# A change to a kernel

A Trainium2 kernel in raw Bass. Each change is traced through the code before it is run; then its result is given, and at the end why.

## The inputs

From the reference program:

~~~python
kernel_name = 'mk_early_fusion_d2_tok_img1024_r4_4190af'
~~~

The reference program's inputs, by name, type and shape:

~~~text
x: float32 [16, 3, 96, 96]
txt: float32 [16, 77, 256]
L0_tok_W: float32 [768, 256]
L0_tok_b: float32 [256]
L0_tok_cls_token: float32 [1, 1, 256]
L0_attn_Wqkv: float32 [256, 768]
L0_attn_bqkv: float32 [768]
L0_attn_Wproj: float32 [256, 256]
L0_attn_bproj: float32 [256]
L0_ffn_W1: float32 [8, 256, 1024]
L0_ffn_b1: float32 [8, 1024]
L0_ffn_W2: float32 [8, 1024, 256]
L0_ffn_b2: float32 [8, 256]
L0_ffn_Wr: float32 [256, 8]
L0_ffn_br: float32 [8]
L1_attn_qkv_w: float32 [256, 256]
L1_attn_temp: float32 [16, 1]
L1_attn_out_w: float32 [256, 256]
L1_attn_out_b: float32 [256]
L1_ffn_weight: float32 [256, 256]
L1_ffn_bias: float32 [256]
L1_ffn_so_conv_w: float32 [64, 4]
L1_ffn_so_conv_b: float32 [64]
L1_ffn_so_gamma: float32 [64]
L1_ffn_so_beta: float32 [64]
L1_ffn_so_lin_w: float32 [256, 64]
L1_ffn_so_lin_b: float32 [256]
L1_ffn_si_conv_w: float32 [64, 4]
L1_ffn_si_conv_b: float32 [64]
L1_ffn_si_gamma: float32 [64]
L1_ffn_si_beta: float32 [64]
L1_ffn_si_lin_w: float32 [256, 64]
L1_ffn_si_lin_b: float32 [256]
~~~

## The kernel

This version passes the check below. Parts that the changes do not touch are left out, as marked.

~~~python
from contextlib import ExitStack
import concourse.bass as bass
from concourse import mybir
F32 = mybir.dt.float32
BF16 = mybir.dt.bfloat16
ALU = mybir.AluOpType
ACT = mybir.ActivationFunctionType
AX = mybir.AxisListType
B = 16
T = 114
NP = 36
C = 256
KT = C // 128
PK = 768 // 128
GB = 4
G = B // GB
GT = GB * T
NH, HD = 16, 16
HQ = 4
NQ = NH // HQ
# ... lines 21 to 35 left out
def early_fusion(nc: bass.Bass, patches, h_base, tok_w, wkv, wq, bkv, bq, wproj, bproj, mask4, ident,
                 w1, b1, w2, b2, wr, br, route_consts, tssa_w, temp, head_of, head_to, out_w, out_b,
                 conv_col, conv_mask, conv_b, gamma, beta, lin_w, lin_b, ffn_w, ffn_bias, out):
    with ExitStack() as ctx:
        def sb(name, shape, dt=F32):
            return ctx.enter_context(nc.sbuf_tensor(name, shape, dt))
        def sem(name):
            return ctx.enter_context(nc.semaphore(name))
        bank = [ctx.enter_context(nc.psum_tensor(f"bank{i}", [128, 512], F32)) for i in range(8)]
        x_rows = nc.dram_tensor("x_rows", (B * T + 128, ROW), F32, kind="Internal").ap()
        h_rows = nc.dram_tensor("h_rows", (B * T + 128, C), F32, kind="Internal").ap()
        H = sb("h", [T, B, C])
        ID = sb("identity", [128, 128])
        EP = sb("eps", [128, 1])
        ONE = sb("ones_row", [1, 128])
        XN = sb("x_normed", [T, GB, C])
        XT = sb("x_normed_T", [128, KT, GT])
        ST = sb("ln_stats", [T, B, 6])
        MV = sb("ln_mean_var", [T, B, 2])
        SD = sb("ln_std", [T, B])
        RS = sb("ln_rstd", [T, B])
        h_loaded = sem("h_loaded")
        consts_loaded = sem("consts_loaded")
        const_set = sem("const_set")
        waited = sem("waited")
        def finish_norm(stage):
            stats_made, std_made, aggregated = (sem(f"{stage}_{n}") for n in ("stats", "std", "aggr"))
            def on_vector(dve):
                for b in range(B):
                    ins = dve.bn_aggr(MV[:, b, :], ST[:, b, :])
                ins.then_inc(aggregated, 1)
                dve.wait_ge(std_made, 1)
                dve.reciprocal(RS[:, :], SD[:, :]).then_inc(stats_made, 1)
                dve.wait_ge(stats_made, 1)
            def on_scalar(act):
                act.wait_ge(aggregated, 1)
                act.activation(SD[:, :], MV[:, :, 1], ACT.Sqrt, bias=EP[0:T, :]).then_inc(std_made, 1)
            return on_vector, on_scalar
        with ExitStack() as p1:
            PT = p1.enter_context(nc.sbuf_tensor("patches_T", [128, GB // 2, PK, 128], F32))
            TW = p1.enter_context(nc.sbuf_tensor("tok_w", [128, PK, C], F32))
            patches_loaded, tok_w_loaded = sem("patches_loaded"), sem("tok_w_loaded")
            tok_in_psum, tok_added = sem("tok_in_psum"), sem("tok_added")
            with nc.Block() as block:
                @block.sync
                def _(sp):
                    sp.dma_start(TW[:], tok_w).then_inc(tok_w_loaded, 16)
                    sp.dma_start(H[:], h_base).then_inc(h_loaded, 16)
                    sp.dma_start(ID[:], ident).then_inc(consts_loaded, 16)
                    sp.dma_start(PT[:], patches[0]).then_inc(patches_loaded, 16)
                    with sp.Fori(1, G) as g:
                        sp.wait_ge(tok_in_psum, g * 2)
                        sp.dma_start(PT[:], patches[bass.ds(g, 1)].rearrange("a p q k m -> (a p) q k m")).then_inc(patches_loaded, 16)
                @block.tensor
                def _(pe):
                    pe.wait_ge(tok_w_loaded, 16)
                    with pe.Fori(0, G) as g:
                        pe.wait_ge(patches_loaded, g * 16 + 16)
                        for q in range(2):
                            pe.wait_ge(tok_added, g * GB + 2 * q + 1)
                            for k in range(PK):
                                mm = pe.matmul(bank[q][:, 0:C], PT[:, q, k, :], TW[:, k, :], start=k == 0, stop=k == PK - 1)
                            mm.then_inc(tok_in_psum, 1)
                @block.vector
                def _(dve):
# ... lines 101 to 103 left out
                    with dve.Fori(0, G) as g:
                        for q in range(2):
                            dve.wait_ge(tok_in_psum, g * 2 + q + 1)
                            for j in range(2):
                                b = g * GB + 2 * q + j
                                rows = H[0:NP + 1, bass.ds(b, 1), :].rearrange("p a c -> p (a c)")
                                dve.tensor_tensor(rows, bank[q][64 * j:64 * j + NP + 1, 0:C], rows, ALU.add).then_inc(tok_added, 1)
                        dve.wait_ge(tok_added, g * GB + GB + 3)
                        for j in range(GB):
                            b = g * GB + j
                            dve.bn_stats(ST[:, bass.ds(b, 1), :].rearrange("p a c -> p (a c)"),
                                         H[:, bass.ds(b, 1), :].rearrange("p a c -> p (a c)")).then_inc(const_set, 1)
                    dve.wait_ge(const_set, B)
        def after(eng, signal, value):
            eng.wait_ge(signal, value)
            eng.sem_inc(waited, 1)
        def normalise(dve, g, xn_ready):
            for j in range(GB):
                b = g * GB + j
                dve.tensor_scalar(XN[:, j, :], H[:, bass.ds(b, 1), :].rearrange("p a c -> p (a c)"),
                                  MV[:, bass.ds(b, 1), 0], RS[:, bass.ds(b, 1)],
                                  ALU.subtract, ALU.mult).then_inc(xn_ready, 1)
        def row(t, b):
            return t[:, bass.ds(b, 1), :].rearrange("p a c -> p (a c)")
        with ExitStack() as p2:
            def psb(name, shape, dt=F32):
                return p2.enter_context(nc.sbuf_tensor(name, shape, dt))
            WKV = psb("wkv", [128, KT, NH * 32])
            WQ = psb("wq", [128, KT, NH * 32])
            BKV = psb("bkv", [128, NH])
            BQ = psb("bq", [128, NH])
            WP = psb("wproj", [128, KT, C])
            BP = psb("bproj", [T, C])
# ... lines 137 to 145 stand in the diff
            YT = psb("y_T", [128, 2, GT])
# ... lines 147 to 180 stand in the diff
                    def move_probs(g, q, b):
                        n = 4 * q + b
# ... lines 183 to 223 stand in the diff
                        s = bank[b][0:T, 0:GT].rearrange("p (h s) -> p h s", h=HQ)
                        dve.tensor_reduce(MX[:, b, :], s, AX.X, ALU.max).then_inc(max_made, 1)
                        if q >= 2:
                            dve.wait_ge(pT_in_psum, g * 16 + 4 * (q - 2) + b + 1)
                        dve.wait_ge(max_made, n)
                        dve.tensor_tensor(PR[:, q % 2, b, :].rearrange("p (h s) -> p h s", h=HQ), s,
                                          MX[:, b, :].rearrange("p (h a) -> p h a", a=1).to_broadcast([T, HQ, T]),
                                          ALU.subtract).then_inc(s_shifted, 1)
                    def norm_y(g, q):
# ... lines 233 to 277 stand in the diff
                            for b in range(GB):
                                mm = pe.matmul(bank[b][0:T, h * T:h * T + T], Q[32 * b:32 * b + HD, r:r + T],
# ... lines 280 to 358 stand in the diff
            XG = psb("moe_rows", [T, B, ROW])
            KEEPB = psb("kept_bf", [T, E, B], BF16)
            W1 = psb("w1", [128, 2, KT, HID])
            W2 = psb("w2", [128, 2, HT, C])
            B1 = psb("b1", [128, 2, HT])
            RC = psb("route_consts", [128, RCOLS])
            IDX = psb("token_of_slot", [128, E, NBLK], I32)
            TB = psb("expert_counts", [1, 3 * E], I32)
            iota1, thr, pidx, pad, negpad, bidx, reset, tri = (RC[:, a:b] for a, b in zip(RAT[:-1], RAT[1:]))
            wld = [sem(f"experts_loaded{i}") for i in range(2)]
            def load_expert(sp, e, s):
                for dst, src in ((W1[:, s], w1), (W2[:, s], w2), (B1[:, s], b1)):
                    src = src[e] if isinstance(e, int) else src[bass.ds(e, 1)]
                    if not isinstance(e, int):
                        src = src.rearrange("a p k n -> (a p) k n") if len(src.shape) == 4 else src.rearrange("a p k -> (a p) k")
                    sp.dma_start(dst, src).then_inc(wld[s], 16)
            with ExitStack() as p3a:
                def psb(name, shape, dt=F32):
                    return p3a.enter_context(nc.sbuf_tensor(name, shape, dt))
                WR = psb("wr", [128, KT, E])
                BR = psb("br", [E, 1])
                B2 = psb("b2", [E, C])
                LT = psb("logits_T", [E, GT])
                LG = psb("logits", [T, GB, E])
                M8 = psb("logits_sorted", [T, GB, E])
                KEEP = psb("kept", [T, GB, E])
                EX = psb("gate_exp", [T, GB, E])
                SM = psb("gate_sum", [T, GB])
                GT8 = psb("gates", [T, GB, E])
                GTT = psb("gates_T", [E, GT])
                ZR = psb("zero_rows", [128, ROW])
                ld = sem("router_loaded")
                xn_ready, xnT_in_psum, xnT_ready = sem("m_xn"), sem("m_xnT_psum"), sem("m_xnT")
                lT_in_psum, lT_ready, l_in_psum = sem("lT_psum"), sem("lT"), sem("l_psum")
                gate, gate_exp, gT_in_psum, gT_ready = sem("gate"), sem("gate_exp_made"), sem("gT_psum"), sem("gT")
                bias_in_psum, bias_added = sem("b2_psum"), sem("b2_added")
                x_copied, zeros_set, rows_stored = sem("x_copied"), sem("zeros_set"), sem("rows_stored")
                on_vector, on_scalar = finish_norm("ln2")
                with nc.Block() as block:
                    @block.sync
                    def _(sp):
                        for dst, src in ((WR, wr), (BR, br), (B2, b2), (RC, route_consts)):
                            sp.dma_start(dst[:], src).then_inc(ld, 16)
# ... lines 402 to 406 left out
                        with sp.Fori(0, G) as g:
                            four = bass.ds(g * GB, GB)
# ... lines 409 to 411 left out
                            sp.wait_ge(bias_added, g * GB + 2 * GB)
                            sp.dma_start(h_rows[0:B * T, :].rearrange("(b t) c -> t b c", t=T)[:, four, :], H[:, four, :]).then_inc(rows_stored, 16)
                        sp.wait_ge(rows_stored, 16 * (2 + 2 * G))
                    @block.gpsimd
                    def _(pool):
                        pool.memset(ZR[:], 0.0).then_inc(zeros_set, 1)
                        with pool.Fori(0, G) as g:
                            after(pool, xn_ready, g * GB + GB)
                            pool.tensor_copy(XG[:, bass.ds(g * GB, GB), 0:C], XN[:]).then_inc(x_copied, 1)
                    @block.scalar
                    def _(act):
                        on_scalar(act)
                        act.wait_ge(ld, 64)
                        with act.Fori(0, G) as g:
                            for k in range(KT):
                                act.wait_ge(xnT_in_psum, g * KT + k + 1)
                                act.activation(XT[:, k, :], bank[4 + k][:, 0:GT], ACT.Copy).then_inc(xnT_ready, 1)
                            act.wait_ge(lT_in_psum, g + 1)
                            act.activation(LT[:], bank[0][0:E, 0:GT], ACT.Identity, bias=BR[:]).then_inc(lT_ready, 1)
# ... lines 431 to 433 left out
                            act.activation(GTT[:], bank[2][0:E, 0:GT], ACT.Copy).then_inc(gT_ready, 1)
                    @block.vector
                    def _(dve):
                        on_vector(dve)
                        dve.sem_inc(bias_added, GB)
                        with dve.Fori(0, G) as g:
                            four = bass.ds(g * GB, GB)
                            normalise(dve, g, xn_ready)
                            dve.wait_ge(l_in_psum, g + 1)
                            dve.tensor_copy(LG[:], bank[1][0:T, 0:GB * E].rearrange("p (b e) -> p b e", e=E)).then_inc(gate, 1)
                            after(dve, gate, g * 7 + 1)
# ... lines 445 to 448 left out
                            second = M8[:, :, 1:2].to_broadcast([T, GB, E])
                            dve.tensor_tensor(KEEPB[:, :, four].rearrange("p e b -> p b e"), LG[:], second, ALU.is_ge)
                            dve.tensor_tensor(KEEP[:], LG[:], second, ALU.is_ge)
                            dve.tensor_tensor(EX[:], LG[:], M8[:, :, 0:1].to_broadcast([T, GB, E]), ALU.subtract).then_inc(gate, 1)
                            dve.wait_ge(gate_exp, g + 1)
                            dve.tensor_tensor(EX[:], EX[:], KEEP[:], ALU.mult).then_inc(gate, 1)
                            dve.wait_ge(gate, g * 7 + 4)
                            dve.tensor_reduce(SM[:], EX[:], AX.X, ALU.add).then_inc(gate, 1)
# ... lines 457 to 459 left out
                            inv = SM[:].rearrange("p (b a) -> p b a", a=1).to_broadcast([T, GB, E])
                            dve.tensor_tensor(XG[:, four, C:C + E], EX[:], inv, ALU.mult)
                            dve.tensor_tensor(GT8[:], EX[:], inv, ALU.mult).then_inc(gate, 1)
                            for j in range(GB):
                                b = g * GB + j
                                dve.wait_ge(bias_in_psum, g * GB + j + 1)
                                dve.tensor_tensor(row(H, b), bank[3 + 4 * (j % 2)][0:T, 0:C], row(H, b), ALU.add).then_inc(bias_added, 1)
                            dve.wait_ge(x_copied, g + 1)
                        dve.wait_ge(gate, 7 * G)
                        dve.wait_ge(bias_added, B + GB)
                    @block.tensor
                    def _(pe):
                        pe.wait_ge(ld, 64)
                        with pe.Fori(0, G) as g:
                            pe.wait_ge(xn_ready, g * GB + GB)
                            for k in range(KT):
                                for b in range(GB):
                                    mm = pe.transpose(bank[4 + k][:, b * T:b * T + T], XN[:, b, k * 128:k * 128 + 128], ID[0:T, 0:T])
                                mm.then_inc(xnT_in_psum, 1)
                            pe.wait_ge(xnT_ready, g * KT + KT)
                            for k in range(KT):
                                mm = pe.matmul(bank[0][0:E, 0:GT], WR[:, k, :], XT[:, k, :], start=k == 0, stop=k == KT - 1)
                            mm.then_inc(lT_in_psum, 1)
                            after(pe, lT_ready, g + 1)
                            for b in range(GB):
                                mm = pe.transpose(bank[1][0:T, b * E:b * E + E], LT[:, b * T:b * T + T], ID[0:E, 0:E])
                            mm.then_inc(l_in_psum, 1)
                            pe.wait_ge(gate, g * 7 + 7)
                            for b in range(GB):
                                mm = pe.transpose(bank[2][0:E, b * T:b * T + T], GT8[:, b, :], ID[0:T, 0:T])
                            mm.then_inc(gT_in_psum, 1)
                            pe.wait_ge(gT_ready, g + 1)
                            for b in range(GB):
                                pe.wait_ge(bias_added, g * GB + b + GB - 1)
                                pe.matmul(bank[3 + 4 * (b % 2)][0:T, 0:C], GTT[:, b * T:b * T + T], B2[:, :], start=True, stop=True).then_inc(bias_in_psum, 1)
            with ExitStack() as p3b:
                def psb(name, shape, dt=F32):
                    return p3b.enter_context(nc.sbuf_tensor(name, shape, dt))
                TRI = psb("before", [T, T], BF16)
# ... lines 499 to 513 left out
                with nc.Block() as block:
                    @block.tensor
                    def _(pe):
# ... lines 517 to 527 left out
                    def _(dve):
# ... lines 529 to 533 left out
                        def last(t, k):
                            return t.rearrange("p (n a) -> p n a", a=1).to_broadcast([t.shape[0], t.shape[1], k])
# ... lines 536 to 567 left out
            with ExitStack() as p3c:
                def psb(name, shape, dt=F32):
                    return p3c.enter_context(nc.sbuf_tensor(name, shape, dt))
# ... lines 571 to 581 left out
                h_back = [sem(f"h_back{g}") for g in range(G)]
# ... lines 583 to 593 left out
                with nc.Block() as block:
                    @block.sync
                    def _(sp):
# ... lines 597 to 604 left out
                        for g in range(G):
                            sp.dma_start(H[:, g * GB:g * GB + GB, :], h_rows[g * GT:g * GT + GT, :].rearrange("(b t) c -> t b c", t=T)).then_inc(h_back[g], 16)
                    @block.gpsimd
                    def _(pool):
                        def gather(made):
                            after(pool, idx_copied, made)
                            pool.indirect_dma_start(GX[:], None, x_rows, bass.IndirectOffsetOnAxis(ap=IG[:], axis=0)).then_inc(gathered, 16)
                        def add_rows(n, made):
                            after(pool, idx_copied, made)
                            after(pool, y_scaled, n + 1)
                            pool.indirect_dma_start(h_rows, bass.IndirectOffsetOnAxis(ap=IS[:], axis=0), YW[:], None, compute_op=ALU.add).then_inc(scattered, 16)
# ... lines 616 to 620 left out
                        def body(u, e, s, p):
                            pool.wait_ge(gathered, u * 16 + 16)
                            pool.wait_ge(xT_in_psum, u + 1)
                            after(pool, weight_copied, u + 1)
                            pool.tensor_copy(IG[:], IF[:, bass.ds(u + 1, 1)]).then_inc(idx_copied, 1)
                            gather(u * 2 + 3)
                            after(pool, scattered, u * 16 + 16)
                            pool.tensor_copy(IS[:], IF[:, bass.ds(u, 1)]).then_inc(idx_copied, 1)
                            add_rows(u + 1, u * 2 + 4)
                        blocks(pool, body)
                    @block.scalar
                    def _(act):
# ... lines 633 to 637 left out
                        def body(u, e, s, p):
                            act.wait_ge(wld[s], p * 48 + 48)
                            for i in range(HT):
                                act.wait_ge(hid_in_psum, u * HT + i + 1)
                                at = 128 * (i // 4)
                                act.activation(HB[:, i, :], bank[i % 4][:, at:at + 128], ACT.Gelu, bias=B1[:, s, i:i + 1]).then_inc(hid_ready, 1)
                            move_xT(u + 1)
                        blocks(act, body)
                    @block.vector
                    def _(dve):
# ... lines 648 to 659 left out
                        def body(u, e, s, p):
# ... lines 661 to 676 left out
                    def _(pe):
# ... lines 678 to 684 left out
                        def body(u, e, s, p):
# ... lines 686 to 701 left out
        with ExitStack() as p4:
            def psb(name, shape, dt=F32):
                return p4.enter_context(nc.sbuf_tensor(name, shape, dt))
# ... lines 705 to 728 left out
            xn_ready, xnT_in_psum, xnT_ready = sem("t_xn"), sem("t_xnT_psum"), sem("t_xnT")
            w_in_psum, w_ready, chain, norms_made = sem("w_psum"), sem("w_ready"), sem("tssa_chain"), sem("norms_made")
            s_in_psum, s_shifted, pi_exp, pi_made = sem("ts_psum"), sem("ts_shifted"), sem("pi_exp"), sem("pi_made")
            piT_in_psum, piT_ready, pie_in_psum, pie_ready, piw_made = sem("piT_psum"), sem("piT"), sem("pie_psum"), sem("pie"), sem("piw")
            oT_made, o_in_psum, h_added, bias_added, st_made = sem("oT"), sem("to_psum"), sem("t_h_added"), sem("t_bias"), sem("t_stats_made")
            on_vector, on_scalar = finish_norm("ln3")
            def four(t, g):
                return t[:, :, g * GB:g * GB + GB, :]
            with nc.Block() as block:
                @block.sync
                def _(sp):
                    for dst, src in ((AW, tssa_w), (OW, out_w), (OB, out_b), (TM, temp), (HO, head_of), (HTO, head_to)):
                        sp.dma_start(dst[:], src).then_inc(ld, 16)
                @block.gpsimd
                def _(pool):
                    pool.wait_ge(ld, 96)
                    for g in range(G):
                        pool.wait_ge(xn_ready, g * GB + GB)
                        hs = H[:, g * GB:g * GB + GB, :]
                        pool.tensor_tensor(hs, hs, OB[:].rearrange("p (a c) -> p a c", a=1).to_broadcast([T, GB, C]), ALU.add).then_inc(bias_added, 1)
                    for g in range(G):
                        pool.wait_ge(pie_ready, g + 1)
                        pool.tensor_tensor(four(PIW, g), four(PIE, g), four(WT, g), ALU.mult).then_inc(piw_made, 1)
                @block.scalar
                def _(act):
                    on_scalar(act)
                    def project(g):
                        for k in range(KT):
                            act.wait_ge(w_in_psum, g * KT + k + 1)
                            w = bank[2 * (g % 2) + k][:, 0:GT].rearrange("p (b t) -> p b t", t=T)
                            act.activation(four(WSQ, g)[:, k], w, ACT.Square)
                            ins = act.activation(four(WT, g)[:, k], w, ACT.Copy)
                        ins.then_inc(w_ready, 1)
# ... lines 762 to 796 left out
                def _(dve):
# ... lines 798 to 855 left out
                    def add_to_h(g):
                        dve.wait_ge(bias_added, g + 1)
                        for b in range(g * GB, g * GB + GB):
                            dve.wait_ge(o_in_psum, b + 1)
                            dve.tensor_tensor(H[:, b, :], bank[4 + b % 4][0:T, 0:C], H[:, b, :], ALU.add).then_inc(h_added, 1)
                        for b in range(g * GB, g * GB + GB):
                            dve.wait_ge(h_added, b + 1)
                            dve.bn_stats(ST[:, b, :], H[:, b, :]).then_inc(st_made, 1)
# ... lines 864 to 886 left out
                def _(pe):
                    pe.wait_ge(ld, 96)
                    def project(g):
# ... lines 890 to 903 left out
                    def scores(h):
                        pe.wait_ge(norms_made, h + 1)
                        for b in range(h * HB_, h * HB_ + HB_):
                            j = b - h * HB_
                            for k in range(KT):
                                mm = pe.matmul(bank[6 + h][0:T, j * NH:j * NH + NH], WSQ[:, k, b, :], RI[:, k, b, :], start=k == 0, stop=k == KT - 1)
                        mm.then_inc(s_in_psum, 1)
# ... lines 911 to 948 left out
        with ExitStack() as p5:
            def psb(name, shape, dt=F32):
                return p5.enter_context(nc.sbuf_tensor(name, shape, dt))
# ... lines 952 to 965 left out
            CST = psb("bn_stats", [128, G, 6])
# ... lines 967 to 969 left out
            xn_ready, xnT_in_psum, xnT_ready = sem("f_xn"), sem("f_xnT_psum"), sem("f_xnT")
# ... lines 971 to 973 left out
            on_vector, on_scalar = finish_norm("ln4")
            with nc.Block() as block:
                @block.sync
                def _(sp):
                    for dst, src in ((CC, conv_col), (CM, conv_mask), (CB, conv_b), (GA, gamma), (BE, beta), (LW, lin_w), (LB, lin_b), (FW, ffn_w), (FB, ffn_bias)):
                        sp.dma_start(dst[:], src).then_inc(ld, 16)
                @block.gpsimd
                def _(pool):
# ... lines 982 to 985 left out
                    with pool.Fori(0, G) as g:
                        after(pool, xn_ready, g * GB + GB)
                        pool.tensor_copy(X4[:, bass.ds(g * GB, GB), :], XN[:]).then_inc(x_kept, 1)
                        hs = H[:, bass.ds(g * GB, GB), :]
# ... lines 990 to 992 left out
                def _(act):
# ... lines 994 to 1010 left out
                def _(dve):
# ... lines 1012 to 1029 left out
                def _(pe):
# ... lines 1031 to 1050 left out
            EE = psb("score_exp", [T, 2, 2, C])
            E8 = psb("top8_exp", [T, 2, 2, 8])
            REM = psb("score_rest", [T, 2, 2, C])
# ... lines 1054 to 1060 left out
            xab, l_in_psum, m8, ee, top, picked, xs_ready, os_ready, xsT_in_psum, xsT, in_psum, oo = (
# ... lines 1062 to 1096 left out
                    def exp_scores(b, s):
                        if not (isinstance(b, int) and b < 2):
                            act.wait_ge(picked, b - 1)
                        act.wait_ge(m8, b * 2 + 2)
                        for r in range(2):
                            act.activation(EE[:, s, r, :], bank[2 * s + r][0:T, 0:C], ACT.Exp, bias=NM[:, s, r:r + 1],
                                           accum_out=SS[:, s, r:r + 1])
                            ins = act.activation(E8[:, s, r, :], M8[:, s, r, :], ACT.Exp, bias=NM[:, s, r:r + 1])
                        ins.then_inc(ee, 1)
# ... lines 1106 to 1150 left out
                def _(sp):
                    for s in range(2):
                        sp.sem_inc(stored[s], 16)
                    with sp.Fori(0, B // 2) as i:
                        for s in range(2):
                            sp.wait_ge(oo, made(i * 2 + s))
                            sp.dma_start(out[bass.ds(i * 2 + s, 1)].rearrange("b t c -> t (b c)"), OO[:, s, :]).then_inc(stored[s], 16)
                    for s in range(2):
                        sp.wait_ge(stored[s], 16 * (B // 2) + 16)
# ... lines 1160 to 1206 left out
    o["bkv"] = np.tile(np.concatenate([bb[1], bb[2]], -1).T, (GB, 1))
    o["bq"] = np.tile(np.concatenate([bb[0], np.zeros_like(bb[0])], -1).T, (GB, 1))
# ... lines 1209 to 1212 left out
    o["mask4"] = np.tile(m, (1, HQ)).astype(f)
# ... lines 1214 to 1235 left out
    both = lambda n: np.concatenate([a[f"L1_ffn_so_{n}"], a[f"L1_ffn_si_{n}"]]).reshape(-1, 1)
# ... lines 1237 to 1253 left out
~~~

## The check

Each version is built for the chip and then run in the instruction-level simulator with its race detector on. The run must end, and the outputs must be finite and agree with the reference within bounds. A version can fail by a data race, a semaphore race, a deadlock, NaN or inf, wrong values, a read of memory that it has not written, or a refusal by the build. The simulator fills memory that was never written with NaN and refuses most reads of bytes that still belong to an earlier tile. The race detector takes semaphore waits and drains, with what follows from them, as order. Queue order serves between TensorE's matmuls and transposes, except in the row-tile case below; on another engine it does not order a compute instruction's write after an earlier compute instruction's read, whatever the distance. It also counts as data races, when nothing orders them, two engines on one PSUM bank and 32-partition quadrant, reads included; two matmuls from different row tiles of one tiling mode into one bank and quadrant; and two Pool instructions in which different Q7 cores both read or both write the same 16 partitions, the cores being counted from each operand's start partition. A wait on an engine's compute instruction covers its earlier compute instructions. Most reads of SBUF or PSUM bytes last written under another tensor's name are refused, padding included.

## Change 1, to the kernel above

~~~diff
--- before.py
+++ after.py
@@ -137,9 +137,92 @@
             MF = psb("mask4_f", [T, GT])
             MK = psb("mask4", [T, GT], BF16)
             IB = psb("identity_bf", [128, 128], BF16)
+            KVA = psb("kv_T_all", [128, G, T * NH])
+            QA = psb("q_T_all", [128, G, T * NH])
+            VS = psb("v_rows", [T, NH, GB, 32])
+            attn_w_loaded = sem("attn_w_loaded")
+            v_frame_set, mask_made = sem("v_frame_set"), sem("mask_made")
+            xn_ready, xnT_in_psum, xnT_ready = sem("a_xn"), sem("a_xnT_psum"), sem("a_xnT")
+            kv_in_psum, q_in_psum, kv_made, q_made = sem("kv_psum"), sem("q_psum"), sem("kv_made"), sem("q_made")
+            bias_added = sem("bproj_added")
+            on_vector, on_scalar = finish_norm("ln1")
+            n_loads = 7
+            with ExitStack() as p2a:
+                XN2 = p2a.enter_context(nc.sbuf_tensor("attn_x", [T, 2, GB, C], F32))
+                XTA = p2a.enter_context(nc.sbuf_tensor("attn_x_T", [128, KT, GB, G, T], F32))
+                with nc.Block() as block:
+                    @block.sync
+                    def _(sp):
+                        for dst, src in ((WKV, wkv), (WQ, wq), (BKV, bkv), (BQ, bq), (WP, wproj), (BP, bproj), (MF, mask4)):
+                            sp.dma_start(dst[:], src).then_inc(attn_w_loaded, 16)
+                    @block.gpsimd
+                    def _(pool):
+                        pool.memset(VS[:, :, :, HD:32], 0.0).then_inc(v_frame_set, 1)
+                        pool.wait_ge(v_frame_set, 1)
+                        pool.memset(VS[:, :, :, HD:HD + 1], 1.0).then_inc(v_frame_set, 1)
+                        pool.wait_ge(attn_w_loaded, 16 * n_loads)
+                        for g in range(G):
+                            pool.wait_ge(xn_ready, g * GB + GB)
+                            hs = H[:, g * GB:g * GB + GB, :]
+                            pool.tensor_tensor(hs, hs, BP[:].rearrange("p (a c) -> p a c", a=1).to_broadcast([T, GB, C]), ALU.add).then_inc(bias_added, 1)
+                        pool.wait_ge(bias_added, G)
+                        pool.wait_ge(v_frame_set, 2)
+                    @block.scalar
+                    def _(act):
+                        on_scalar(act)
+                        for g in range(G):
+                            for k in range(KT):
+                                act.wait_ge(xnT_in_psum, g * KT + k + 1)
+                                act.activation(XTA[:, k, :, g, :], bank[4 + 2 * (g % 2) + k][:, 0:GT].rearrange("p (b t) -> p b t", t=T), ACT.Copy).then_inc(xnT_ready, 1)
+                        act.wait_ge(attn_w_loaded, 16 * n_loads)
+                        for c in range(NH):
+                            act.wait_ge(kv_in_psum, c + 1)
+                            act.activation(KVA[:].rearrange("p g (t c) -> p g t c", c=NH)[:, :, :, c], bank[c % 2][:, 0:GT].rearrange("p (g t) -> p g t", t=T),
+                                           ACT.Identity, bias=BKV[:, c:c + 1]).then_inc(kv_made, 1)
+                        act.wait_ge(kv_made, NH)
+                    @block.vector
+                    def _(dve):
+                        on_vector(dve)
+                        for g in range(G):
+                            if g >= 2:
+                                dve.wait_ge(xnT_in_psum, (g - 1) * KT)
+                            for j in range(GB):
+                                b = g * GB + j
+                                dve.tensor_scalar(XN2[:, g % 2, j, :], H[:, b, :], MV[:, b, 0:1], RS[:, b:b + 1], ALU.subtract, ALU.mult).then_inc(xn_ready, 1)
+                        dve.wait_ge(attn_w_loaded, 16 * n_loads)
+                        dve.wait_ge(consts_loaded, 16)
+                        dve.tensor_copy(IB[:], ID[:])
+                        dve.tensor_copy(MK[:], MF[:]).then_inc(mask_made, 1)
+                        for c in range(NH):
+                            dve.wait_ge(q_in_psum, c + 1)
+                            dve.tensor_scalar(QA[:].rearrange("p g (t c) -> p g t c", c=NH)[:, :, :, c], bank[2 + c % 2][:, 0:GT].rearrange("p (g t) -> p g t", t=T),
+                                              BQ[:, c:c + 1], None, ALU.add).then_inc(q_made, 1)
+                        dve.wait_ge(q_made, NH)
+                        dve.wait_ge(mask_made, 1)
+                    @block.tensor
+                    def _(pe):
+                        pe.wait_ge(consts_loaded, 16)
+                        for g in range(G):
+                            pe.wait_ge(xn_ready, g * GB + GB)
+                            if g >= 2:
+                                pe.wait_ge(xnT_ready, (g - 1) * KT)
+                            for k in range(KT):
+                                for b in range(GB):
+                                    mm = pe.transpose(bank[4 + 2 * (g % 2) + k][:, b * T:b * T + T], XN2[:, g % 2, b, k * 128:k * 128 + 128], ID[0:T, 0:T])
+                                mm.then_inc(xnT_in_psum, 1)
+                        pe.wait_ge(attn_w_loaded, 16 * n_loads)
+                        pe.wait_ge(xnT_ready, G * KT)
+                        for c in range(NH):
+                            for w, first, in_psum, emptied in ((WKV, 0, kv_in_psum, kv_made), (WQ, 2, q_in_psum, q_made)):
+                                if c >= 2:
+                                    pe.wait_ge(emptied, c - 1)
+                                for k in range(KT):
+                                    for j in range(GB):
+                                        mm = pe.matmul(bank[first + c % 2][32 * j:32 * j + 32, 0:GT], w[:, k, c * 32:c * 32 + 32],
+                                                       XTA[:, k, j].rearrange("p g t -> p (g t)"), start=k == 0, stop=k == KT - 1)
+                                mm.then_inc(in_psum, 1)
             KV = psb("kv_T", [128, T * NH])
             Q = psb("q_T", [128, T * NH])
-            VS = psb("v_rows", [T, NH, GB, 32])
             PR = psb("probs", [T, 2, GB, GT])
             PTR = psb("probs_T", [T, 2, GB, GT])
             MX = psb("row_max", [T, GB, HQ])
@@ -147,34 +230,27 @@
             RD = psb("row_sum_recip", [T, HQ, GB])
             YN = psb("y_normed", [T, GB, C])
             YNT = psb("y_normed_T", [128, KT, GT])
-            attn_w_loaded = sem("attn_w_loaded")
-            v_frame_set, mask_made = sem("v_frame_set"), sem("mask_made")
-            xn_ready, xnT_in_psum, xnT_ready = sem("a_xn"), sem("a_xnT_psum"), sem("a_xnT")
-            qkv_in_psum, qkv_ready = sem("qkv_psum"), sem("qkv")
+            q_copied, kv_copied = sem("q_copied"), sem("kv_copied")
             vT_in_psum, v_ready = sem("vT_psum"), sem("v_ready")
             s_in_psum, s_shifted, max_made, p_ready = sem("s_psum"), sem("s_shifted"), sem("max_made"), sem("p_ready")
             pT_in_psum, pT_ready = sem("pT_psum"), sem("pT")
             y_in_psum, yT_ready, yrow_in_psum, y_normed, rd_made = (sem(n) for n in ("y_psum", "yT", "yrow_psum", "y_normed", "rd_made"))
-            ynT_in_psum, ynT_ready, proj_in_psum, h_added, bias_added = (sem(n) for n in ("ynT_psum", "ynT", "proj_psum", "h_added", "bproj_added"))
-            st_made = sem("a_stats_made")
-            on_vector, on_scalar = finish_norm("ln1")
-            n_loads = 7
+            ynT_in_psum, ynT_ready, proj_in_psum, h_added, st_made = (sem(n) for n in ("ynT_psum", "ynT", "proj_psum", "h_added", "a_stats_made"))
+            def groups(eng, body):
+                body(0, False)
+                with eng.Fori(1, G) as g:
+                    body(g, True)
             with nc.Block() as block:
-                @block.sync
-                def _(sp):
-                    for dst, src in ((WKV, wkv), (WQ, wq), (BKV, bkv), (BQ, bq), (WP, wproj), (BP, bproj), (MF, mask4)):
-                        sp.dma_start(dst[:], src).then_inc(attn_w_loaded, 16)
                 @block.gpsimd
                 def _(pool):
-                    pool.wait_ge(attn_w_loaded, 16 * n_loads)
-                    with pool.Fori(0, G) as g:
-                        pool.wait_ge(xn_ready, g * GB + GB)
-                        hs = H[:, bass.ds(g * GB, GB), :]
-                        pool.tensor_tensor(hs, hs, BP[:].rearrange("p (a c) -> p a c", a=1).to_broadcast([T, GB, C]), ALU.add).then_inc(bias_added, 1)
+                    def body(g, late):
+                        if late:
+                            after(pool, s_in_psum, g * 16)
+                        pool.tensor_copy(Q[:], QA[:, bass.ds(g, 1), :].rearrange("p a n -> p (a n)")).then_inc(q_copied, 1)
+                        pool.tensor_copy(KV[:], KVA[:, bass.ds(g, 1), :].rearrange("p a n -> p (a n)")).then_inc(kv_copied, 1)
+                    groups(pool, body)
                 @block.scalar
                 def _(act):
-                    on_scalar(act)
-                    act.wait_ge(v_frame_set, 1)
                     def exp_scores(g, q, b):
                         act.wait_ge(s_shifted, g * 16 + 4 * q + b + 1)
                         act.activation(PR[:, q % 2, b, :], PR[:, q % 2, b, :], ACT.Exp, scale=HD ** -0.5).then_inc(p_ready, 1)
@@ -183,41 +259,32 @@
                         act.wait_ge(pT_in_psum, g * 16 + n + 1)
                         act.activation(PTR[:, q % 2, b, :], bank[4 + n % 2][0:T, 0:GT], ACT.Copy).then_inc(pT_ready, 1)
                     def move_y(g, q):
-                        act.wait_ge(y_in_psum, g * 4 + q + 1)
+                        act.wait_ge(y_in_psum, g * NQ + q + 1)
                         act.activation(YT[:, q % 2, :], bank[6][:, 0:GT], ACT.Copy).then_inc(yT_ready, 1)
-                    with act.Fori(0, G) as g:
-                        for k in range(KT):
-                            act.wait_ge(xnT_in_psum, g * KT + k + 1)
-                            act.activation(XT[:, k, :], bank[4 + k][:, 0:GT], ACT.Copy).then_inc(xnT_ready, 1)
+                    def move_normed(g):
+                        for k in range(KT):
+                            act.wait_ge(ynT_in_psum, g * KT + k + 1)
+                            act.activation(YNT[:, k, :], bank[6 + k][:, 0:GT], ACT.Copy).then_inc(ynT_ready, 1)
+                    def body(g, late):
+                        for b in range(GB):
+                            exp_scores(g, 0, b)
                         for q in range(NQ):
                             act.wait_ge(vT_in_psum, g * NQ + q + 1)
                             act.activation(VS[:, HQ * q:HQ * q + HQ, :, 0:HD],
                                            bank[4 + q % 2][0:T, :].rearrange("p (h b d) -> p h b d", h=HQ, b=GB)[:, :, :, HD:2 * HD],
                                            ACT.Copy).then_inc(v_ready, 1)
-                        for b in range(GB):
-                            exp_scores(g, 0, b)
+                        if late:
+                            move_normed(g - 1)
                         for q in range(NQ):
                             for b in range(GB):
                                 move_probs(g, q, b)
                                 if q + 1 < NQ:
                                     exp_scores(g, q + 1, b)
                             move_y(g, q)
-                        for k in range(KT):
-                            act.wait_ge(ynT_in_psum, g * KT + k + 1)
-                            act.activation(YNT[:, k, :], bank[4 + k][:, 0:GT], ACT.Copy).then_inc(ynT_ready, 1)
+                    groups(act, body)
+                    move_normed(G - 1)
                 @block.vector
                 def _(dve):
-                    on_vector(dve)
-                    dve.memset(VS[:, :, :, HD:32], 0.0).then_inc(rd_made, 1)
-                    dve.wait_ge(rd_made, 1)
-                    dve.memset(VS[:, :, :, HD:HD + 1], 1.0).then_inc(v_frame_set, 1)
-                    dve.sem_inc(yT_ready, 1)
-                    dve.sem_inc(y_normed, 1)
-                    dve.sem_inc(h_added, GB)
-                    dve.wait_ge(attn_w_loaded, 16 * n_loads)
-                    dve.wait_ge(consts_loaded, 16)
-                    dve.tensor_copy(IB[:], ID[:])
-                    dve.tensor_copy(MK[:], MF[:]).then_inc(mask_made, 1)
                     def shift_scores(g, q, b):
                         n = g * 16 + 4 * q + b + 1
                         dve.wait_ge(s_in_psum, n)
@@ -233,45 +300,40 @@
                         dve.wait_ge(yrow_in_psum, g * NQ + q + 1)
                         y = bank[7][0:T, :].rearrange("p (h b d) -> p h b d", h=HQ, b=GB)
                         dve.reciprocal(RD[:], y[:, :, :, HD]).then_inc(rd_made, 1)
-                        dve.wait_ge(rd_made, g * NQ + q + 2)
+                        dve.wait_ge(rd_made, g * NQ + q + 1)
                         dve.tensor_tensor(YN[:].rearrange("p b (h d) -> p h b d", d=HD)[:, HQ * q:HQ * q + HQ],
                                           y[:, :, :, 0:HD],
                                           RD[:].rearrange("p h (b a) -> p h b a", a=1).to_broadcast([T, HQ, GB, HD]),
                                           ALU.mult).then_inc(y_normed, 1)
-                    with dve.Fori(0, G) as g:
-                        normalise(dve, g, xn_ready)
-                        for n in range(8):
-                            dve.wait_ge(qkv_in_psum, g * 8 + n + 1)
-                            dst, bias = (KV, BKV) if n < 4 else (Q, BQ)
-                            c0 = 4 * (n % 4)
-                            dve.tensor_tensor(dst[:].rearrange("p (t c) -> p c t", c=NH)[:, c0:c0 + 4, :],
-                                              bank[n % 4][:, 0:GT].rearrange("p (c t) -> p c t", c=4),
-                                              bias[:, c0:c0 + 4].rearrange("p (c a) -> p c a", a=1).to_broadcast([128, 4, T]),
-                                              ALU.add).then_inc(qkv_ready, 1)
+                    def add_to_h(g):
+                        for j in range(GB):
+                            b = g * GB + j
+                            dve.wait_ge(proj_in_psum, g * 2 + j // 2 + 1)
+                            dve.tensor_tensor(row(H, b), bank[6 + j // 2][0:T, (j % 2) * C:(j % 2) * C + C], row(H, b), ALU.add).then_inc(h_added, 1)
+                            dve.wait_ge(h_added, g * GB + j + 1)
+                            dve.bn_stats(row(ST, b), row(H, b)).then_inc(st_made, 1)
+                    def body(g, late):
                         for q in range(NQ):
-                            if q == NQ - 1:
+                            if q == 3:
                                 norm_y(g, 0)
                             for b in range(GB):
                                 shift_scores(g, q, b)
-                        for q in range(1, NQ):
-                            norm_y(g, q)
-                        dve.wait_ge(bias_added, g + 1)
-                        for j in range(GB):
-                            b = g * GB + j
-                            dve.wait_ge(proj_in_psum, g * GB + j + 1)
-                            dve.tensor_tensor(row(H, b), bank[j][0:T, 0:C], row(H, b), ALU.add).then_inc(h_added, 1)
-                            dve.wait_ge(h_added, g * GB + j + 1 + GB)
-                            dve.bn_stats(row(ST, b), row(H, b)).then_inc(st_made, 1)
+                            if late and q == 0:
+                                norm_y(g - 1, NQ - 1)
+                            if late and q == 1:
+                                add_to_h(g - 1)
+                        norm_y(g, 1)
+                        norm_y(g, 2)
+                    groups(dve, body)
+                    norm_y(G - 1, NQ - 1)
+                    add_to_h(G - 1)
                     dve.wait_ge(st_made, B)
                 @block.tensor
                 def _(pe):
-                    pe.wait_ge(consts_loaded, 16)
-                    pe.wait_ge(attn_w_loaded, 16 * n_loads)
-                    pe.wait_ge(mask_made, 1)
                     def scores(g, q):
                         for b in range(GB):
-                            if q:
-                                pe.wait_ge(s_shifted, g * 16 + 4 * (q - 1) + b + 1)
+                            if q or not isinstance(g, int):
+                                pe.wait_ge(s_shifted, g * 16 + 4 * q - 3 + b)
                             pe.matmul(bank[b][0:T, 0:GT], IB[0:T, 0:T], MK[:, :], start=True, stop=False, skip_group_check=True)
                         for h in range(HQ):
                             r = (HQ * q + h) * T
@@ -280,79 +342,85 @@
                                                KV[32 * b:32 * b + HD, r:r + T], start=False, stop=True, skip_group_check=True)
                                 if h == HQ - 1:
                                     mm.then_inc(s_in_psum, 1)
+                    def transpose_v(g, late):
+                        for q in range(NQ):
+                            if q >= 2:
+                                pe.wait_ge(v_ready, g * NQ + q - 1)
+                            elif late:
+                                pe.wait_ge(pT_ready, g * 16)
+                            for h in range(HQ):
+                                r = (HQ * q + h) * T
+                                mm = pe.transpose(bank[4 + q % 2][0:T, h * 128:h * 128 + 128], KV[:, r:r + T], ID[:, :])
+                            mm.then_inc(vT_in_psum, 1)
                     def transpose_probs(g, q):
                         for b in range(GB):
                             n = 4 * q + b
                             if n >= 2:
                                 pe.wait_ge(pT_ready, g * 16 + n - 1)
+                            else:
+                                pe.wait_ge(v_ready, g * NQ + NQ)
                             pe.wait_ge(p_ready, g * 16 + n + 1)
                             for h in range(HQ):
                                 mm = pe.transpose(bank[4 + n % 2][0:T, h * T:h * T + T], PR[:, q % 2, b, h * T:h * T + T], ID[0:T, 0:T])
                             mm.then_inc(pT_in_psum, 1)
-                    def apply_probs(g, q):
+                    def apply_probs(g, q, late):
                         pe.wait_ge(pT_ready, g * 16 + 4 * q + 4)
-                        pe.wait_ge(yT_ready, g * NQ + q + 1)
+                        if q:
+                            pe.wait_ge(yT_ready, g * NQ + q)
+                        elif late:
+                            pe.wait_ge(h_added, g * GB)
                         for h in range(HQ):
                             for b in range(GB):
                                 mm = pe.matmul(bank[6][32 * b:32 * b + 32, h * T:h * T + T], VS[:, HQ * q + h, b, :],
                                                PTR[:, q % 2, b, h * T:h * T + T], start=True, stop=True)
                         mm.then_inc(y_in_psum, 1)
                     def y_rows(g, q):
-                        pe.wait_ge(yT_ready, g * NQ + q + 2)
-                        pe.wait_ge(y_normed, g * NQ + q + 1)
+                        pe.wait_ge(yT_ready, g * NQ + q + 1)
+                        if q:
+                            pe.wait_ge(y_normed, g * NQ + q)
                         for h in range(HQ):
                             mm = pe.transpose(bank[7][0:T, h * 128:h * 128 + 128], YT[:, q % 2, h * T:h * T + T], ID[:, :])
                         mm.then_inc(yrow_in_psum, 1)
-                    with pe.Fori(0, G) as g:
-                        pe.wait_ge(xn_ready, g * GB + GB)
+                    def transpose_y(g):
+                        pe.wait_ge(y_normed, g * NQ + NQ)
                         for k in range(KT):
                             for b in range(GB):
-                                mm = pe.transpose(bank[4 + k][:, b * T:b * T + T], XN[:, b, k * 128:k * 128 + 128], ID[0:T, 0:T])
-                            mm.then_inc(xnT_in_psum, 1)
-                        pe.wait_ge(xnT_ready, g * KT + KT)
-                        pe.wait_ge(h_added, g * GB + GB)
-                        for n in range(8):
-                            if n >= 4:
-                                pe.wait_ge(qkv_ready, g * 8 + n - 3)
-                            w = WKV if n < 4 else WQ
-                            for c in range(4):
-                                col = (4 * (n % 4) + c) * 32
-                                for k in range(KT):
-                                    for b in range(GB):
-                                        mm = pe.matmul(bank[n % 4][32 * b:32 * b + 32, c * T:c * T + T], w[:, k, col:col + 32],
-                                                       XT[:, k, b * T:b * T + T], start=k == 0, stop=k == KT - 1)
-                            mm.then_inc(qkv_in_psum, 1)
-                        for q in range(NQ):
-                            pe.wait_ge(qkv_ready, g * 8 + 4)
-                            if q >= 2:
-                                pe.wait_ge(v_ready, g * NQ + q - 1)
-                            for h in range(HQ):
-                                r = (HQ * q + h) * T
-                                mm = pe.transpose(bank[4 + q % 2][0:T, h * 128:h * 128 + 128], KV[:, r:r + T], ID[:, :])
-                            mm.then_inc(vT_in_psum, 1)
-                        pe.wait_ge(qkv_ready, g * 8 + 8)
-                        scores(g, 0)
-                        pe.wait_ge(v_ready, g * NQ + NQ)
-                        for q in range(NQ):
-                            if q + 1 < NQ:
-                                scores(g, q + 1)
-                            transpose_probs(g, q)
-                            if q:
-                                y_rows(g, q - 1)
-                            apply_probs(g, q)
-                        y_rows(g, NQ - 1)
-                        pe.wait_ge(y_normed, g * NQ + NQ + 1)
-                        pe.wait_ge(pT_ready, g * 16 + 16)
-                        for k in range(KT):
-                            for b in range(GB):
-                                mm = pe.transpose(bank[4 + k][:, b * T:b * T + T], YN[:, b, k * 128:k * 128 + 128], ID[0:T, 0:T])
+                                mm = pe.transpose(bank[6 + k][:, b * T:b * T + T], YN[:, b, k * 128:k * 128 + 128], ID[0:T, 0:T])
                             mm.then_inc(ynT_in_psum, 1)
+                    def project(g):
                         pe.wait_ge(ynT_ready, g * KT + KT)
-                        pe.wait_ge(s_shifted, g * 16 + 16)
                         for b in range(GB):
                             for k in range(KT):
-                                mm = pe.matmul(bank[b][0:T, 0:C], YNT[:, k, b * T:b * T + T], WP[:, k, :], start=k == 0, stop=k == KT - 1)
-                            mm.then_inc(proj_in_psum, 1)
+                                mm = pe.matmul(bank[6 + b // 2][0:T, (b % 2) * C:(b % 2) * C + C], YNT[:, k, b * T:b * T + T], WP[:, k, :], start=k == 0, stop=k == KT - 1)
+                            if b % 2:
+                                mm.then_inc(proj_in_psum, 1)
+                    def body(g, late):
+                        pe.wait_ge(q_copied, g + 1)
+                        pe.wait_ge(kv_copied, g + 1)
+                        scores(g, 0)
+                        transpose_v(g, late)
+                        if late:
+                            y_rows(g - 1, NQ - 1)
+                        scores(g, 1)
+                        if late:
+                            transpose_y(g - 1)
+                        transpose_probs(g, 0)
+                        if late:
+                            project(g - 1)
+                        scores(g, 2)
+                        apply_probs(g, 0, late)
+                        transpose_probs(g, 1)
+                        y_rows(g, 0)
+                        apply_probs(g, 1, late)
+                        scores(g, 3)
+                        for q in range(2, NQ):
+                            transpose_probs(g, q)
+                            y_rows(g, q - 1)
+                            apply_probs(g, q, late)
+                    groups(pe, body)
+                    y_rows(G - 1, NQ - 1)
+                    transpose_y(G - 1)
+                    project(G - 1)
         with ExitStack() as p3:
             def psb(name, shape, dt=F32):
                 return p3.enter_context(nc.sbuf_tensor(name, shape, dt))
~~~

### Trace

1. Hunks in order.
 - Hunk 1 adds `KVA`, `QA` and an earlier `VS`. A first block under `p2a` (`XN2`, `XTA`) normalises, transposes and projects all groups. Its banks are 4-7 for transposes, 0/1 for KV and 2/3 for Q. Its new semaphores are `kv_in_psum`, `q_in_psum`, `kv_made` and `q_made`.
 - Hunk 2 adds `q_copied` and `kv_copied`, drops the `qkv_*` pair, and adds `groups`, with trip 0 static and trips 1..3 in a Fori. Pool now copies `QA`/`KVA` into `Q`/`KV`.
 - Hunk 3, scalar: scores before V, `move_normed` from banks 6/7, delayed one group. The DVE seeding of semaphores is removed.
 - Hunk 4, vector: `rd_made` unseeded; `norm_y(g-1,3)` and `add_to_h(g-1)` move into the next group.
 - Hunk 5, tensor: the same delay, with `transpose_y` and `project` in banks 6/7.

2. Space. Base tensors are about 25.8 KB per partition. p2 up to `VS` is 14384 + 2*29184 + 8192 = 80944 bytes. p2a adds 8192 + 14592, about 129.5 KB in all. The second block instead adds `KV`, `Q`, `PR`, `PTR`, `YT`, `YN`, `YNT` and small ones, 55296, about 162 KB. The Trainium skill's SBUF page gives about 208 KiB usable, so there is room.

3. Does the layout still match? `XTA[:, k, :, g, :]` holds (j, t); the matmul reads `XTA[:, k, j]` as (g t), 456 contiguous columns, within 512. Output lands on partitions 32j, columns g*T+t, i.e. batch 4g+j. `KVA` takes it at index t*16+c in slab g, the old "(t c)" layout. The bias is column c on all partitions, as in the removed code. Both k steps of a quadrant share one bank; start at k=0 clears only the written quadrant, so interleaved j groups are independent.

4. First block, rotations. g=2: DVE waits `xnT_in_psum` >= 2, transposes of g=0 done, before rewriting `XN2` slot 0. PE waits `xnT_ready` >= 2, so banks 4/5 are emptied. g=3: 4 and 4, likewise. Projection c=2 waits `kv_made` >= 1 and `q_made` >= 1, the readers of banks 0 and 2; c=15 waits 14, which is c=13 on banks 1 and 3. ScalarE reads only 0/1 and 4-7 and DVE only 2/3, so the two never meet.

5. Can Pool's bias addition race with normalisation? It waits `xn_ready` >= 4g+4, and `bias_added` is awaited before the block ends. `add_to_h` no longer waits for it, but runs in the next block. The `VS` memsets overlap in column 16; `wait_ge(v_frame_set, 1)` sits between them and 2 is awaited at the end. `IB` precedes `MK`, and `mask_made` covers both. All Pool operands start at partition 0, so the cores keep their own partitions.

6. p2a memory reused by `KV`, `Q`, `PR`: the last reads of `XTA` are covered by `kv_made`/`q_made` = 16. Is anything read before being written under its new name? `KV` and `Q` are copied whole over 128 partitions; `PR`, `PTR`, `MX`, `RD` are written on T partitions before use. `YT` takes all 128 partitions from bank 6, which four 32-row outputs fill. `VS` keeps one name throughout. Nothing stale is read.

7. Pool overwriting `Q`/`KV` at g=1 waits `s_in_psum` >= 16. The last increments come from `scores(0,3)`, which PE issues after `transpose_v(0)`; matmuls complete in program order, so both readers of `KV` are covered. At g=3 the value is 48, three full groups.

8. Banks 0-3. At g=1, q=0, b=0 PE waits `s_shifted` >= 13, exactly (0,3,0); b=3 waits 16. The same chain orders DVE's rewrite of `MX[:, b]` after its own earlier read. `PR` for q<2 of a late group has no explicit wait; `scores(g,0)` follows `transpose_probs(g-1,3)` on PE, and DVE waits for those scores, which closes it.

9. Banks 4/5. A late `transpose_v` waits `pT_ready` >= 16g; q=2,3 wait for the V copy two back. `transpose_probs` n<2 waits `v_ready` >= 4g+4. `VS` for g is rewritten only after `vT_in_psum` of g, itself after `apply_probs(g-1,3)`. `PTR` slot 0 at (g,2) is written after `transpose_probs(g,2)`, which follows `apply_probs(g,0)`; slot 0 at (g,0) follows `apply_probs(g-1,2)`.

10. Banks 6/7, the riskiest sharing. `y_rows(g-1,3)` waits `yT_ready` = 4g (bank 6 read) and `y_normed` = 4g-1 (bank 7 read). `transpose_y(g-1)` waits `y_normed` >= 4g, so both banks are free. `project(g-1)` waits `ynT_ready` >= 2g, both copies done. b=0,1 share bank 6, but the b=0 group is complete before b=1 starts, and DVE reads bank 6 only after the increment at b=1: `proj_in_psum` 2(g-1)+1. `apply_probs(g,0)` waits `h_added` >= 4g, all four additions, so bank 6 is free, and bank 7 for `y_rows(g,0)` too.

11. `YN`, `RD`, `YT`. `norm_y(g,0)` needs `y_rows(g,0)`, issued after `transpose_y(g-1)`, which had waited for the last `y_normed`; that orders both `YN` and the same-engine `RD` reuse. For q>0, `y_rows` waits `y_normed` 4g+q. `YT` slot q%2 is rewritten after `apply_probs(g,q)`, which follows `y_rows` two back.

12. Does trip g=1 stall?
 - PE `scores(1,0)` runs; DVE shifts; ScalarE exps q=0, then V copies.
 - PE `y_rows(0,3)` runs; DVE `norm_y(0,3)`; PE `scores(1,1)` and `transpose_y(0)`.
 - ScalarE `move_normed(0)` precedes `move_probs(1,0,*)`, matching PE's order. DVE shifts q=1 before `add_to_h(0)`, so ScalarE's exp of q=1 is served. `project(0)` and `scores(1,2)` precede `apply_probs(1,0)`, which waits for additions that can run.
 - `move_y(1,0)` precedes the q=1 moves; PE issues `apply_probs(1,0)` before `transpose_probs(1,1)`. Shift q=2 needs only q=0 transposes. `y_rows(1,0)` precedes `scores(1,3)`, and DVE runs `norm_y(1,0)` before shift q=3. No cycle.
 - The tail runs `y_rows(3,3)`, `transpose_y(3)`, `project(3)` against `move_normed(3)`, `norm_y(3,3)`, `add_to_h(3)`.

13. Removed seeds. `yT_ready`, `y_normed`, `h_added` and `rd_made` lost their initial increments, and every printed wait dropped the offset: `rd_made` g*NQ+q+1, `h_added` g*GB+j+1. Each counter has one incrementing engine, so no semaphore race shows.

14. Row tiles: score matmuls from row group b go only to bank b. Operand legality: no Pool access to PSUM; Pool copies are SBUF to SBUF; `tensor_scalar` with None as second scalar needs only one op. Only line 182 onward's known helpers are partly unprinted context; nothing decisive hides there.

15. Weighing: no fault was found. The riskiest new access is `apply_probs(g,0)` into bank 6 after projection, closed by `pe.wait_ge(h_added, g * GB)`. The forecast is that the version will pass, with residual risk in builder details.

Verdict before the run: it passes the check (chance of passing: 88 in 100).

### Result

The version passed the check.

## Why change 1 passed

A near version failed with a data race:

~~~text
PsumBankConflict: PSUM bank conflict (core 0): DVE READ(bank6) and the earlier PE WRITE(bank6) both use PSUM bank 6, partitions 0-31, and nothing orders them: the earlier instruction is PE instruction #660 and engine DVE is only synchronized with PE instructions through #658.
Prior Instruction I-1737 :  PE Matmult out=[dt.float32@bank6_set+256:[[512, 114], [1, 256]]] in=[dt.float32@wproj_set+256:[[512, 128], [1, 256]], dt.float32@y_normed_T_set+570:[[912, 128], [1, 114]]] start_tensor_calc=False stop_tensor_calc=True tile_size=(128, 128) tile_position=(0, 0)  update:S[proj_psum]++1
[cut]
~~~

From that version to this one:

~~~diff
--- before.py
+++ after.py
@@ -309,5 +309,5 @@
                         for j in range(GB):
                             b = g * GB + j
-                            dve.wait_ge(proj_in_psum, g * GB + j + 1)
+                            dve.wait_ge(proj_in_psum, g * 2 + j // 2 + 1)
                             dve.tensor_tensor(row(H, b), bank[6 + j // 2][0:T, (j % 2) * C:(j % 2) * C + C], row(H, b), ALU.add).then_inc(h_added, 1)
                             dve.wait_ge(h_added, g * GB + j + 1)
@@ -393,5 +393,6 @@
                             for k in range(KT):
                                 mm = pe.matmul(bank[6 + b // 2][0:T, (b % 2) * C:(b % 2) * C + C], YNT[:, k, b * T:b * T + T], WP[:, k, :], start=k == 0, stop=k == KT - 1)
-                            mm.then_inc(proj_in_psum, 1)
+                            if b % 2:
+                                mm.then_inc(proj_in_psum, 1)
                     def body(g, late):
                         pe.wait_ge(q_copied, g + 1)
~~~

The easiest place to break is projection in banks 6 and 7. Two batches share one bank: `bank[6 + b // 2][0:T, (b % 2) * C:(b % 2) * C + C]`. If DVE adds batch 0 from bank 6 while TensorE still writes batch 1 there, two engines touch one bank and quadrant, although the columns differ. The PSUM page states this as a hazard by bank and quadrant, not by address, and the message applies the same rule.

The near version incremented `proj_in_psum` after every batch, and DVE waited for `g * GB + j + 1`. For j = 0 that wait is met once batch 0 is done, while the batch 1 matmuls are unordered. The message shows it: a DVE read of bank 6 against PE instruction #660, a write at offset 256 with `y_normed_T_set+570`. 570 = 456 + 114, so k = 1, b = 1; DVE was synchronised only through #658, two matmuls earlier.

Here `if b % 2:` increments only when a bank's pair is finished, and `proj_in_psum, g * 2 + j // 2 + 1` asks 1, 1, 2, 2 for group 0. The next writer of bank 6, `apply_probs(g, 0)`, waits `h_added` >= 4g, which covers all four reads.

On a chip. No chip run of this version is shown, and a pass in the simulator leaves that open.

The trace in hindsight. The forecast was right. Step 10 decided it: it found the pair of batches in bank 6 and that "DVE reads bank 6 only after the increment at b=1", which is precisely what the near version lacked. Its count 2(g-1)+1 agrees with the code for group g-1.

Step 8 is right that "the same chain orders DVE's rewrite of `MX[:, b]` after its own earlier read". Its numbers are for q=0 of g=1; for every other q, and for q=0 of every later group, PE waits `s_shifted` 16g+4q-3+b before the scores that DVE then awaits.

Step 2's totals can be recounted from the printed shapes and constants. Step 14 calls the helpers from line 182 onward "partly unprinted context"; the kernel and the diff together print the attention helpers there whole, and its conclusion that nothing decisive hides there stands. The pass settles the doubts about space and order in the simulator.

To carry over. When a change packs two matmul results into one PSUM bank for another engine to read, check that the reader's wait covers the last write to that bank and quadrant, not just the columns it reads, or that each write it does not cover waits for that read.
